# A change to a kernel

A Trainium2 kernel in raw Bass. Each change is traced through the code before it is run; then its result is given, and at the end why.

## The inputs

From the reference program:

~~~python
kernel_name = 'mk_prb_d1_jaxref_r8_ec6bf3'
_drawn_inputs = setup_inputs
def setup_inputs(seed: int=0):
    np.random.seed(seed)
    _w = jnp.asarray
    def _L0_attn_setup():
        import jax, jax.numpy as jnp
        import numpy as np
        import math
        EMB = 128
        HEADS = 16
        B, S = (2, 256)
        key = jax.random.key(seed)
        k_x, k_wq, k_bq, k_wu, k_bu = jax.random.split(key, 5)
        lim = 1.0 / math.sqrt(EMB)
        x = jax.random.normal(k_x, (B, S, EMB), dtype=jnp.float32)
        wq = jax.random.uniform(k_wq, (EMB, EMB), jnp.float32, -lim, lim)
        bq = jax.random.uniform(k_bq, (EMB,), jnp.float32, -lim, lim)
        wu = jax.random.uniform(k_wu, (EMB, EMB), jnp.float32, -lim, lim)
        bu = jax.random.uniform(k_bu, (EMB,), jnp.float32, -lim, lim)
        return {'x': x, 'wq': wq, 'bq': bq, 'wu': wu, 'bu': bu}
    _L0_attn_in = _L0_attn_setup()
    def _L0_ffn_setup():
        import jax, jax.numpy as jnp
        import numpy as np
        D_IN, D_HID = (128, 512)
        def _ternary(key, shape):
            return jax.random.randint(key, shape, -1, 2).astype(jnp.float32)
        def _tlin(x, w, s):
            return jnp.einsum('bsi,oi->bso', x, w) * s
        key = jax.random.key(seed)
        ks = jax.random.split(key, 12)
        inv = lambda fan: 1.0 / np.sqrt(fan).astype(np.float32)
        return {'x': jax.random.normal(ks[0], (4, 256, D_IN), dtype=jnp.float32), 'w1_w': _ternary(ks[1], (D_HID, D_IN)), 'w1_s': jax.random.uniform(ks[2], (D_HID,), dtype=jnp.float32) * inv(D_IN), 'w2_w': _ternary(ks[3], (D_HID, D_IN)), 'w2_s': jax.random.uniform(ks[4], (D_HID,), dtype=jnp.float32) * inv(D_IN), 'h1_w': _ternary(ks[5], (D_HID, D_HID)), 'h1_s': jax.random.uniform(ks[6], (D_HID,), dtype=jnp.float32) * inv(D_HID), 'h2_w': _ternary(ks[7], (D_HID, D_HID)), 'h2_s': jax.random.uniform(ks[8], (D_HID,), dtype=jnp.float32) * inv(D_HID), 'w3_w': _ternary(ks[9], (D_IN, D_HID)), 'w3_s': jax.random.uniform(ks[10], (D_IN,), dtype=jnp.float32) * inv(D_HID)}
    _L0_ffn_in = _L0_ffn_setup()
    _d = {'L0_attn_x': _L0_attn_in['x'], 'L0_attn_wq': _L0_attn_in['wq'], 'L0_attn_bq': _L0_attn_in['bq'], 'L0_attn_wu': _L0_attn_in['wu'], 'L0_attn_bu': _L0_attn_in['bu'], 'L0_ffn_w1_w': _L0_ffn_in['w1_w'], 'L0_ffn_w1_s': _L0_ffn_in['w1_s'], 'L0_ffn_w2_w': _L0_ffn_in['w2_w'], 'L0_ffn_w2_s': _L0_ffn_in['w2_s'], 'L0_ffn_h1_w': _L0_ffn_in['h1_w'], 'L0_ffn_h1_s': _L0_ffn_in['h1_s'], 'L0_ffn_h2_w': _L0_ffn_in['h2_w'], 'L0_ffn_h2_s': _L0_ffn_in['h2_s'], 'L0_ffn_w3_w': _L0_ffn_in['w3_w'], 'L0_ffn_w3_s': _L0_ffn_in['w3_s']}
    _x0 = _d['L0_attn_x']
    _d['L0_attn_x'] = jax.random.normal(jax.random.fold_in(jax.random.key(seed), 1), (32, 256, 128), dtype=_x0.dtype)
    del _x0
    return _d
def setup_inputs(seed=0):
    import zlib
    import numpy as np
    out = dict(_drawn_inputs(seed))
    spreads = {}
    factors = {}
    for name, (base, spread) in spreads.items():
        noise = np.random.default_rng([zlib.crc32(name.encode()), seed]).standard_normal(out[name].shape)
        drawn = base * np.exp(spread * noise) if base else spread * noise
        out[name] = jnp.asarray(drawn.astype(out[name].dtype))
    for name, factor in factors.items():
        out[name] = (out[name] * factor).astype(out[name].dtype)
    return out
~~~

## The kernel

This version passes the check below. Parts that the changes do not touch are left out, as marked.

~~~python
from contextlib import ExitStack
import numpy as np
import concourse.bass as bass
from concourse import mybir
from concourse.alu_op_type import AluOpType as ALU
F32 = mybir.dt.float32
F32R = mybir.dt.float32r
BF16 = mybir.dt.bfloat16
I32 = mybir.dt.int32
ACT = mybir.ActivationFunctionType
AX = mybir.AxisListType
BATCH, SEQ, EMB, HID = 32, 256, 128, 512
TOKENS = BATCH * SEQ
P = 128
HEADS = 16
HD = EMB // HEADS
NJ = EMB // HD
HEAD_TOK = SEQ // NJ
POS = SEQ
EPS = 1e-5
SCORE_SCALE = 1.0 / float(np.sqrt(EMB))
TT = 512
SUB = TT // P
KB = HID // P
PAIRS = TOKENS // (2 * TT)
HF_RING = 4
OPS = 3 * 2 * KB
FF_SLOTS = 3
W1, W2, H1, H2 = 0, HID, 2 * HID, (2 + KB) * HID
W3 = H2 + KB * HID
WQ = W3 + KB * P
WCOLS = WQ + P
AT = 256
NB = AT // HEAD_TOK
A_TILES = TOKENS // AT
COLG = 4
GROUPS = NB // COLG
NBUF = 4
CHUNKS = POS // P
ROWS = 6 * HD
SHIFT_AT = 96
PARTS_OF_KEYS, PARTS_OF_QUERIES = (0, 0, 0, 1, 1, 2), (0, 1, 2, 0, 1, 0)
PV_ROWS = 32
LOADS = ((0, 0, 1), (1, 0, 1), (2, 0, 2), (4, 1, 2)), ((0, 0, 3), (3, 0, 2), (5, 0, 1))
KEYS_LOADED, QUERIES_LOADED = 16 * len(LOADS[0]), 16 * len(LOADS[1])
def block_of(k):
    return COLG * (k % COLG) + k // COLG
def wait_alone(engine, semaphore, value, passed):
    engine.wait_ge(semaphore, value)
    engine.sem_inc(passed, 1)
def feed_forward(nc, io, mem, sem):
# ... lines 52 to 58 left out
    FREE = 2
    def slot_is_free(pe, p, j):
        before, pair = (j - FF_SLOTS, p) if j >= FF_SLOTS else (j - FF_SLOTS + 18, p - 1)
        if before < 8:
            pe.wait_ge(sem["gated"], FREE + 8 * pair + before + 1)
        elif before < 16:
            pe.wait_ge(sem["gelu_full"], 16 + 16 * pair + 2 * (before - 8) + 2)
        else:
            pe.wait_ge(sem["ff_added"], FREE + 2 * pair + before - 16 + 1)
    def h_ready(pe, p, k):
        pe.wait_ge(sem["h_hi_done"], HF_RING + OPS * p + k)
        pe.wait_ge(sem["h_lo_done"], HF_RING + OPS * p + k)
    with nc.Block() as block:
        @block.sync
        def _(sp):
            def load_x(u, pair, first):
                if not first:
                    wait_alone(sp, sem["sub_normed"], 2 * SUB * pair, sem["sp_passed"])
                src = io["x"].rearrange("(n s p) e -> p n s e", p=P, s=SUB)
                if first:
                    src = src[:, u]
                else:
                    src = src[:, bass.ds(2 * pair + u, 1)].rearrange("p o s e -> p (o s) e")
                sp.dma_start(x_nat[:, u], src).then_inc(sem[f"x_loaded{u}"], 16)
            for u in range(2):
                load_x(u, 0, True)
            staged = y_sum[:, TOKENS - WCOLS:]
            for n, (name, at, blocks, cols) in enumerate((("w1", W1, 1, HID), ("w2", W2, 1, HID), ("h1", H1, KB, HID),
                                                          ("h2", H2, KB, HID), ("w3", W3, KB, P), ("wq", WQ, 1, P))):
                to = staged[:, at:at + blocks * cols].rearrange("p (b c) -> p b c", c=cols)
                sp.dma_start(to, io[name].rearrange("(b p) c -> p b c", p=P)).then_inc(sem["w_loaded"], 16)
            wait_alone(sp, sem["w_split"], 2, sem["sp_passed"])
            half = TOKENS // 2
            sp.dma_start(y_sum[:, half:], io["xT"][:, half:]).then_inc(sem["xT_loaded"], 16)
            def store_q(u, pair):
                wait_alone(sp, sem["q_third"], 2 * pair + u + 1, sem["sp_passed"])
                to = io["q_parts"][:, :, bass.ds((2 * pair + u) * TT, TT)].rearrange("c f t -> f c t")
                sp.dma_start(to, q_part[:, u]).then_inc(sem[f"q_stored{u}"], 16)
            for u in range(2):
                store_q(u, 0)
            with sp.Fori(0, PAIRS - 1) as p:
                for u in range(2):
                    load_x(u, p + 1, False)
                for u in range(2):
                    store_q(u, p + 1)
            for u in range(2):
                wait_alone(sp, sem[f"q_stored{u}"], 16 + 16 * PAIRS, sem["sp_passed"])
        @block.gpsimd
        def _(pool):
            pool.dma_start(mem["ident"][:], io["ident"]).then_inc(sem["small_loaded"], 16)
            for n, name in enumerate(("w1s", "w2s", "h1s", "h2s")):
                pool.dma_start(scales[:, n * KB:(n + 1) * KB], io[name]).then_inc(sem["small_loaded"], 16)
            pool.dma_start(scales[:, 4 * KB:4 * KB + 1], io["w3s"]).then_inc(sem["small_loaded"], 16)
            pool.dma_start(bias_q[:], io["bq"]).then_inc(sem["small_loaded"], 16)
            pool.dma_start(y_sum[:, :TOKENS // 4], io["xT"][:, :TOKENS // 4]).then_inc(sem["xT_first"], 16)
            wait_alone(pool, sem["w_split"], 2, sem["pool_passed"])
            pool.dma_start(y_sum[:, TOKENS // 4:TOKENS // 2], io["xT"][:, TOKENS // 4:TOKENS // 2]).then_inc(sem["xT_second"], 16)
            pool.memset(mem["minus_half"][:], -0.5).then_inc(sem["const_set"], 1)
            wait_alone(pool, sem["const_set"], 1, sem["pool_passed"])
            def inverse_deviation(pair):
                wait_alone(pool, sem["var_ready"], pair + 1, sem["pool_passed"])
                nc.gpsimd.tensor_tensor(rstd[:], var_eps[:], mem["minus_half"][:], ALU.pow).then_inc(sem["rstd_ready"], 1)
            def q_remainders(pair):
                for u in range(2):
                    wait_alone(pool, sem["q_first"], 2 * pair + u + 1, sem["pool_passed"])
                    nc.gpsimd.tensor_tensor(q_rest[:, u], q_full[:, u], q_part[:, u, 0], ALU.subtract).then_inc(sem["q_rest_ready"], 1)
                for u in range(2):
                    wait_alone(pool, sem["q_second"], 2 * pair + u + 1, sem["pool_passed"])
                    nc.gpsimd.tensor_tensor(q_part[:, u, 2], q_rest[:, u], q_part[:, u, 1], ALU.subtract).then_inc(sem["q_third"], 1)
            inverse_deviation(0)
            q_remainders(0)
            with pool.Fori(0, PAIRS - 1) as p:
                inverse_deviation(p + 1)
                q_remainders(p + 1)
        @block.vector
        def _(dve):
# ... lines 135 to 140 left out
            dve.wait_ge(sem["w_hi_done"], 1)
            nc.vector.tensor_tensor(w_lo[:], staged, w_hi[:].bitcast(F32), ALU.subtract).then_inc(sem["w_split"], 2)
            dve.wait_ge(sem["w_split"], 2)
            nc.vector.tensor_reduce(out=mem["lo_max"][:], in_=w_lo[:, :WQ].bitcast(F32), axis=AX.X, op=ALU.max,
                                    apply_absolute_value=True).then_inc(sem["lo_max_ready"], 1)
            dve.wait_ge(sem["lo_sum_ready"], 1)
            nc.vector.tensor_scalar(mem["flag"][:], ps_prep[0:1, 0, 0:1], 0.0, None, ALU.not_equal).then_inc(sem["flag_ready"], 1)
            def norm_inputs(pair):
                for u in range(2):
                    dve.wait_ge(sem[f"x_loaded{u}"], 16 * (pair + 1))
                    for s in range(SUB):
                        nc.vector.bn_stats(out=stats[:, u * SUB + s], in_=x_nat[:, u, s]).then_inc(sem["stats_done"], 1)
                for n in range(2 * SUB):
                    if n == 0:
                        wait_alone(dve, sem["stats_done"], 2 * SUB * (pair + 1), sem["dve_passed"])
                    nc.vector.bn_aggr(out=moments[:, n], in_=stats[:, n]).then_inc(sem["moments_done"], 1)
                dve.wait_ge(sem["moments_done"], 2 * SUB * (pair + 1))
                nc.vector.tensor_scalar(var_eps[:], moments[:, :, 1], EPS, None, ALU.add).then_inc(sem["var_ready"], 1)
                dve.wait_ge(sem["rstd_ready"], pair + 1)
                dve.wait_ge(sem["transposed"], 2 + 2 * pair)
                for n in range(2 * SUB):
                    u, s = n // SUB, n % SUB
                    nc.vector.tensor_scalar(xn_nat[:, u, s], x_nat[:, u, s], moments[:, n, 0:1], rstd[:, n:n + 1],
                                            ALU.subtract, ALU.mult).then_inc(sem["sub_normed"], 1)
            def lo_part(p, k, layer, u, b):
                if layer == 0:
                    dve.wait_ge(sem["gated"], FREE + 8 * p + k + 1)
                else:
                    dve.wait_ge(sem["gelu_full"], 16 + 16 * p + (k - 8) + 1)
                dve.wait_ge(sem["h_hi_done"], HF_RING + OPS * p + k + 1)
                nc.vector.tensor_tensor(h_lo[:, layer % 2, u, b], hf[:, k % HF_RING], h_hi[:, layer % 2, u, b].bitcast(F32),
                                        ALU.subtract).then_inc(sem["h_lo_done"], 1)
            def xn_low(pair):
                for u in range(2):
                    dve.wait_ge(sem["xn_hi_done"], 2 * pair + u + 1)
                    nc.vector.tensor_tensor(xn_lo[:, u], ps_prep[:, u], xn_hi[:, u].bitcast(F32), ALU.subtract).then_inc(sem["xn_lo_done"], 1)
            def pair_of_tiles(p, more):
                for u in range(2):
                    for b in range(KB):
# ... lines 180 to 183 left out
                        nc.vector.scalar_tensor_tensor(out=hf[:, k % HF_RING], in0=ps_ff[:, slot, 1], scalar=scales[:, KB + b:KB + b + 1],
                                                       in1=silu_out[:, k % 2], op0=ALU.mult, op1=ALU.mult).then_inc(sem["gated"], 1)
                        lo_part(p, k, 0, u, b)
                if more:
# ... lines 188 to 198 left out
                for u in range(2):
# ... lines 200 to 202 left out
                    nc.vector.scalar_tensor_tensor(out=to, in0=ps_ff[:, slot, 0], scalar=scales[:, 4 * KB:4 * KB + 1], in1=to,
                                                   op0=ALU.mult, op1=ALU.add).then_inc(sem["ff_added"], 1)
            def q_seconds(pair):
                for u in range(2):
                    dve.wait_ge(sem["q_rest_ready"], 2 * pair + u + 1)
                    nc.vector.tensor_copy(q_part[:, u, 1], q_rest[:, u]).then_inc(sem["q_second"], 1)
            norm_inputs(0)
            xn_low(0)
# ... lines 211 to 219 left out
        def _(act):
            act.sem_inc(sem["gelu_full"], 16)
            act.sem_inc(sem["h_hi_done"], HF_RING)
            act.sem_inc(sem["silu_done"], FREE)
            for u in range(2):
                act.sem_inc(sem[f"q_stored{u}"], 16)
            act.wait_ge(sem["w_loaded"], 6 * 16)
            nc.scalar.activation(w_hi[:], y_sum[:, TOKENS - WCOLS:], ACT.Identity).then_inc(sem["w_hi_done"], 1)
            act.wait_ge(sem["small_loaded"], 7 * 16)
            def xn_high(pair):
                for u in range(2):
                    act.wait_ge(sem["transposed"], 2 + 2 * pair + u + 1)
                    nc.scalar.activation(xn_hi[:, u], ps_prep[:, u], ACT.Identity).then_inc(sem["xn_hi_done"], 1)
            def q_out(pair):
                for u in range(2):
                    act.wait_ge(sem["q_product"], 2 * pair + u + 1)
                    act.wait_ge(sem[f"q_stored{u}"], 16 + 16 * pair)
                    nc.scalar.activation(q_full[:, u], ps_prep[:, u], ACT.Identity, bias=bias_q[:, 0:1])
                    nc.scalar.activation(q_part[:, u, 0], ps_prep[:, u], ACT.Identity, bias=bias_q[:, 0:1]).then_inc(sem["q_first"], 1)
            def silu(p, k):
                act.wait_ge(sem["up_done"], 8 * p + k + 1)
                act.wait_ge(sem["gated"], 8 * p + k + 1)
                nc.scalar.activation(silu_out[:, k % 2], ps_ff[:, k % FF_SLOTS, 0], ACT.Silu, scale=scales[:, k % KB:k % KB + 1]).then_inc(sem["silu_done"], 1)
            def high_copy(p, k):
                act.wait_ge(sem["gated"], FREE + 8 * p + k + 1)
                nc.scalar.activation(h_hi[:, 0, k // KB, k % KB], hf[:, k % HF_RING], ACT.Identity).then_inc(sem["h_hi_done"], 1)
            def gelu(p, layer, u, b):
                k = 8 * layer + KB * u + b
                slot = 8 + (k - 8) // 2
                src = ps_ff[:, slot % FF_SLOTS, b % 2]
                s = scales[:, (1 + layer) * KB + b:(1 + layer) * KB + b + 1]
                act.wait_ge(sem["hidden_done"], 16 * p + (k - 8) + 1)
                nc.scalar.activation(h_hi[:, layer % 2, u, b], src, ACT.Gelu, scale=s).then_inc(sem["h_hi_done"], 1)
                act.wait_ge(sem["h_lo_done"], OPS * p + k + 1)
                act.wait_ge(sem["h_hi_done"], OPS * p + k + 1)
                nc.scalar.activation(hf[:, k % HF_RING], src, ACT.Gelu, scale=s).then_inc(sem["gelu_full"], 1)
            def pair_of_tiles(p, more):
                silu(p, 0)
                for k in range(1, 2 * KB):
                    silu(p, k)
                    high_copy(p, k - 1)
                high_copy(p, 2 * KB - 1)
                for u in range(2):
                    for b in range(KB):
                        gelu(p, 1, u, b)
                if more:
                    xn_high(p + 1)
                for u in range(2):
                    for b in range(KB):
                        gelu(p, 2, u, b)
                    if more and u == 0:
                        q_out(p + 1)
            xn_high(0)
            q_out(0)
            with act.Fori(0, PAIRS - 1) as p:
                pair_of_tiles(p, True)
            pair_of_tiles(PAIRS - 1, False)
        @block.tensor
        def _(pe):
# ... lines 279 to 283 left out
            def transposes(pair, first):
                for u in range(2):
                    pe.wait_ge(sem["sub_normed"], 2 * SUB * pair + SUB * (u + 1))
                    if first:
                        pe.wait_ge(sem["flag_ready"], 1)
                    else:
                        pe.wait_ge(sem["q_first"], 2 * pair + u - 1)
                    for s in range(SUB):
                        last = nc.tensor.transpose(ps_prep[:, u, s * P:(s + 1) * P], xn_nat[:, u, s], mem["ident"][:])
                    last.then_inc(sem["transposed"], 1)
            def q_product(pair):
                for u in range(2):
                    pe.wait_ge(sem["xn_hi_done"], 2 * pair + u + 1)
                    pe.wait_ge(sem["xn_lo_done"], 2 * pair + u + 1)
                    terms = [(w, a) for w in (w_hi, w_lo) for a in (xn_hi, xn_lo)]
                    for n, (w, a) in enumerate(terms):
                        last = nc.tensor.matmul(ps_prep[:, u], w[:, WQ:WQ + P], a[:, u], start=(n == 0), stop=(n == len(terms) - 1))
                    last.then_inc(sem["q_product"], 1)
            def up(p, u, parts):
                for b in range(KB):
                    j = KB * u + b
                    slot_is_free(pe, p, j)
                    for half, at in ((0, W1), (1, W2)):
                        terms = [(w, a) for w in parts for a in (xn_hi, xn_lo)]
                        for n, (w, a) in enumerate(terms):
                            last = nc.tensor.matmul(ps_ff[:, j % FF_SLOTS, half], w[:, at + b * P:at + (b + 1) * P], a[:, u],
                                                    start=(n == 0), stop=(n == len(terms) - 1))
                    last.then_inc(sem["up_done"], 1)
            def hidden(p, layer, u, parts):
                at = (None, H1, H2)[layer]
                h_ready(pe, p, 8 * (layer - 1) + KB * (u + 1))
                for b in range(KB):
# ... lines 316 to 318 left out
                    terms = [(w, h, i) for i in range(KB) for w in parts for h in (h_hi, h_lo)]
                    for n, (w, h, i) in enumerate(terms):
                        c = at + i * HID + b * P
                        last = nc.tensor.matmul(ps_ff[:, j % FF_SLOTS, b % 2], w[:, c:c + P], h[:, (layer - 1) % 2, u, i],
                                                start=(n == 0), stop=(n == len(terms) - 1))
                    last.then_inc(sem["hidden_done"], 1)
            def down(p, u, parts):
                j = 16 + u
                slot_is_free(pe, p, j)
                h_ready(pe, p, 16 + KB * (u + 1))
                terms = [(w, h, i) for i in range(KB) for w in parts for h in (h_hi, h_lo)]
                for n, (w, h, i) in enumerate(terms):
                    c = W3 + i * P
                    last = nc.tensor.matmul(ps_ff[:, j % FF_SLOTS, 0], w[:, c:c + P], h[:, 0, u, i],
                                            start=(n == 0), stop=(n == len(terms) - 1))
                last.then_inc(sem["down_done"], 1)
# ... lines 335 to 347 left out
            def all_pairs(parts):
                with pe.Fori(0, PAIRS - 1) as p:
                    pair_of_tiles(p, True, parts)
                pair_of_tiles(PAIRS - 1, False, parts)
# ... lines 352 to 358 left out
FF_SEMS = ("sp_passed pool_passed dve_passed w_loaded w_hi_done w_split lo_max_ready lo_sum_ready flag_ready const_set small_loaded xT_first xT_second "
           "xT_loaded x_loaded0 x_loaded1 stats_done moments_done var_ready rstd_ready sub_normed transposed "
           "xn_hi_done xn_lo_done q_product q_first q_rest_ready q_second q_third q_stored0 q_stored1 up_done silu_done "
           "gated hidden_done gelu_full h_hi_done h_lo_done down_done ff_added").split()
MAX_FREE = EXP_FREE = PV_FREE = PROJ_FREE = Y_FREE = 2
SHIFT_DMAS = 16 * 3 * CHUNKS
STAGE_DMAS = 16 * COLG
class Tile:
    def __init__(self, lap, at):
        self.lap, self.at = lap, at
    def __add__(self, n):
        return Tile(self.lap, self.at + n)
    def number(self):
        return self.lap * NBUF + self.at
    def laps(self, ring):
        return self.lap * (NBUF // ring) + self.at // ring
    def exists(self):
        return not isinstance(self.lap, int) or 0 <= self.number() < A_TILES
    def past(self, n):
        return not isinstance(self.lap, int) or self.number() >= n
def steps(engine, step):
    loops = (A_TILES - 5) // NBUF
    for t in range(-2, 2):
        step(Tile(0, t))
    with engine.Fori(0, loops) as lap:
        for at in range(2, 2 + NBUF):
            step(Tile(lap, at))
    for t in range(2 + NBUF * loops, A_TILES + 2):
        step(Tile(0, t))
def attention(nc, io, mem, sem):
    qk, qq, v_aug, probs = mem["qk"], mem["qq"], mem["v_aug"], mem["probs"]
    ps_max, ps_exp, ps_pv, ps_misc = mem["ps_max"], mem["ps_exp"], mem["ps_pv"], mem["ps_misc"]
    row_max, neg_max, shift_rest, shift_part = mem["row_max"], mem["neg_max"], mem["shift_rest"], mem["shift_part"]
    o_stage, o_feat, y_sum = mem["o_stage"], mem["o_feat"], mem["y_sum"]
    JC = NJ // CHUNKS
    with nc.Block() as block:
        @block.sync
        def _(sp):
            sp.dma_start(mem["pick"][:], io["pick"]).then_inc(sem["b_small"], 16)
            sp.dma_start(mem["wu"][:], io["wu"]).then_inc(sem["b_small"], 16)
            sp.dma_start(mem["bias_u"][:], io["bu"]).then_inc(sem["b_small"], 16)
            def load(n):
                for to, loads, loaded in ((mem["k_raw"][:, n.at % 2], LOADS[0], sem[f"k_loaded{n.at % 2}"]),
                                          (qq[:, n.at % NBUF], LOADS[1], sem[f"q_loaded{n.at % NBUF}"])):
                    for row, part, many in loads:
                        src = io["q_parts"][part:part + many].rearrange("c (d j) t -> (c d) j t", j=NJ)
                        sp.dma_start(to[row * HD:(row + many) * HD], src[:, :, bass.ds(n.number() * AT, AT)]).then_inc(loaded, 16)
            def shift_rows(n):
                cols = bass.ds(n.number() * AT, AT)
                wait_alone(sp, sem["shift_work"], 3 * (n.number() + 1), sem["sp_passed"])
                for c in range(CHUNKS):
                    for part in range(3):
                        to = io["shift_rows"][part, c * JC:(c + 1) * JC, cols].rearrange("j (b t) -> b j t", t=HEAD_TOK)
                        sp.dma_start(to, shift_part[c * NB:(c + 1) * NB, n.at % 2, part].rearrange("b (j t) -> b j t", t=HEAD_TOK)
                                     ).then_inc(sem["shift_stored"], 16)
                wait_alone(sp, sem["shift_stored"], SHIFT_DMAS * (n.number() + 1), sem["sp_passed"])
                sp.dma_start(qq[SHIFT_AT:SHIFT_AT + 3, n.at % NBUF], io["shift_rows"][:, :, cols]).then_inc(sem[f"shift_set{n.at % 2}"], 16)
            def step(t):
                n = t + 3
                if n.exists():
                    if t.past(1):
                        wait_alone(sp, sem["exp_mm"], NB * t.number(), sem["sp_passed"])
                    if n.past(2):
                        wait_alone(sp, sem["keys_ready"], COLG * (t.number() + 2), sem["sp_passed"])
                    load(n)
                if (t + 1).exists():
                    shift_rows(t + 1)
                n = t + -2
                if n.exists():
                    wait_alone(sp, sem["y_done"], Y_FREE + n.number() + 1, sem["sp_passed"])
                    cols = bass.ds(n.number() * AT, AT)
                    sp.dma_start(io["out"][:, cols], y_sum[:, cols]).then_inc(sem["y_stored"], 16)
            wait_alone(sp, sem["rows_set"], 2, sem["sp_passed"])
            load(Tile(0, 0))
            steps(sp, step)
            wait_alone(sp, sem["y_stored"], 16 * A_TILES, sem["sp_passed"])
        @block.gpsimd
        def _(pool):
            pool.memset(v_aug[:].rearrange("p n c v -> p (n c v)"), 0.0).then_inc(sem["v_set"], 1)
            wait_alone(pool, sem["v_set"], 1, sem["pool_passed"])
            pool.memset(v_aug[:, :, :, HD:2 * HD], 1.0).then_inc(sem["v_set"], 1)
            def shift_rows(n):
                b, done = n.at % 2, 3 * n.number()
                wait_alone(pool, sem["shift_first"], n.number() + 1, sem["pool_passed"])
                nc.gpsimd.tensor_tensor(shift_rest[:], neg_max[:], shift_part[:, b, 0], ALU.subtract).then_inc(sem["shift_work"], 1)
                wait_alone(pool, sem["shift_work"], done + 1, sem["pool_passed"])
                nc.gpsimd.tensor_copy(shift_part[:, b, 1], shift_rest[:]).then_inc(sem["shift_work"], 1)
                wait_alone(pool, sem["shift_work"], done + 2, sem["pool_passed"])
                nc.gpsimd.tensor_tensor(shift_part[:, b, 2], shift_rest[:], shift_part[:, b, 1], ALU.subtract).then_inc(sem["shift_work"], 1)
            def to_features(n):
                b = n.at % 2
                wait_alone(pool, sem["pv_out"], PV_FREE + GROUPS * (n.number() + 1), sem["pool_passed"])
                for c in range(COLG):
                    to = io["o_rows"][:, :, bass.ds(n.number() * AT + c * GROUPS * HEAD_TOK, GROUPS * HEAD_TOK)]
                    src = o_stage[PV_ROWS * c:PV_ROWS * c + 2 * HD, b].rearrange("p j s t -> p j (s t)")
                    pool.dma_start(to, src).then_inc(sem[f"o_written{b}"], 16)
                wait_alone(pool, sem[f"o_written{b}"], STAGE_DMAS * (n.laps(2) + 1), sem["pool_passed"])
                wait_alone(pool, sem["projected"], PROJ_FREE + n.number() - 1, sem["pool_passed"])
                cols = bass.ds(n.number() * AT, AT)
                pool.dma_start(o_feat[:, b], io["o_rows"].rearrange("(w d) j t -> (d j) w t", w=2)[:, :, cols]).then_inc(sem[f"o_read{b}"], 16)
            def step(t):
                if (t + 1).exists():
                    shift_rows(t + 1)
                if (t + -1).exists():
                    to_features(t + -1)
            steps(pool, step)
        @block.vector
        def _(dve):
            dve.sem_inc(sem["max_done"], MAX_FREE)
            dve.sem_inc(sem["y_done"], Y_FREE)
            for rows in (slice(32, 64), slice(64, P)):
                dve.memset(qq[rows].rearrange("p n j t -> p (n j t)"), 0.0).then_inc(sem["rows_set"], 1)
            for rows, value in ((slice(32, 64), 0.0), (slice(64, SHIFT_AT), 0.0), (slice(SHIFT_AT, P), 1.0)):
                dve.memset(qk[rows].rearrange("p n b c -> p (n b c)"), value).then_inc(sem["rows_set"], 1)
            dve.wait_ge(sem["b_small"], 3 * 16)
            dve.wait_ge(sem["rows_set"], 5)
            def keys_in_order(n, part):
                if part == 0:
                    dve.wait_ge(sem[f"k_loaded{n.at % 2}"], KEYS_LOADED * (n.laps(2) + 1))
                    if n.past(4):
                        dve.wait_ge(sem["exp_mm"], NB * (n.number() - 3))
                bs = slice(part * NB // 4, (part + 1) * NB // 4)
                src = mem["k_raw"][:, n.at % 2].rearrange("p j (b t) -> p b j t", t=HEAD_TOK)[:, bs]
                nc.vector.tensor_copy(qk[0:ROWS, n.at % NBUF, bs].rearrange("p b (j t) -> p b j t", t=HEAD_TOK), src).then_inc(sem["keys_ready"], 1)
            for part in range(4):
                keys_in_order(Tile(0, 0), part)
            def step(t):
                n, old = t + 2, t + -2
                b = old.at % 2
                for k in range(NB):
                    if n.exists():
                        at = block_of(k)
                        dve.wait_ge(sem["max_mm"], NB * n.number() + k + 1)
                        nc.vector.tensor_reduce(out=row_max[:, n.at % 2, :, at], in_=ps_max[:, k % 2].rearrange("p (c q) -> p c q", q=POS),
                                                axis=AX.X, op=ALU.max).then_inc(sem["max_done"], 1)
                    if k >= 9 and k % 2 and (t + 3).exists():
                        keys_in_order(t + 3, (k - 9) // 2)
                    if old.exists() and k == 3:
                        dve.wait_ge(sem[f"o_read{b}"], 16 * (old.laps(2) + 1))
                        nc.vector.reciprocal(o_feat[:, b, 1], o_feat[:, b, 1]).then_inc(sem["sum_inverted"], 1)
                    if old.exists() and k == 5:
                        dve.wait_ge(sem["sum_inverted"], old.number() + 1)
                        nc.vector.tensor_tensor(o_feat[:, b, 0], o_feat[:, b, 0], o_feat[:, b, 1], ALU.mult).then_inc(sem["o_normed"], 1)
                    if old.exists() and k == 11:
                        dve.wait_ge(sem["projected"], PROJ_FREE + old.number() + 1)
                        to = y_sum[:, bass.ds(old.number() * AT, AT)]
                        nc.vector.scalar_tensor_tensor(out=to, in0=ps_misc[:, (t.at + 1) % 2, 0:AT], scalar=mem["bias_u"][:, 0:1], in1=to,
                                                       op0=ALU.add, op1=ALU.add).then_inc(sem["y_done"], 1)
            steps(dve, step)
        @block.scalar
        def _(act):
            act.sem_inc(sem["exp_done"], EXP_FREE)
            act.sem_inc(sem["pv_out"], PV_FREE)
            act.wait_ge(sem["v_set"], 2)
            def values_out(n):
                act.wait_ge(sem["max_mm"], NB * (n.number() + 1))
                src = ps_misc[:, n.at % 2, 0:NB * CHUNKS * HD].rearrange("p (c v) -> p c v", v=HD)
                nc.scalar.activation(v_aug[:, n.at % NBUF, :, 0:HD], src, ACT.Copy).then_inc(sem["v_done"], 1)
            def shift_out(n):
                b = n.at % 2
                act.wait_ge(sem["max_turned"], n.number() + 1)
                if n.past(1):
                    act.wait_ge(sem["shift_work"], 3 * n.number())
                if n.past(2):
                    act.wait_ge(sem["shift_stored"], SHIFT_DMAS * (n.number() - 1))
                src = ps_misc[0:CHUNKS * NB, (n.at + 0) % 2, 0:P]
                nc.scalar.activation(neg_max[:], src, ACT.Copy, scale=-1.0)
                nc.scalar.activation(shift_part[:, b, 0], src, ACT.Copy, scale=-1.0).then_inc(sem["shift_first"], 1)
            def pv_out(n, s):
                done = GROUPS * n.number() + s
                act.wait_ge(sem["pv_mm"], PV_FREE + done + 1)
                if s == 0 and n.past(2):
                    act.wait_ge(sem[f"o_written{n.at % 2}"], STAGE_DMAS * n.laps(2))
                nc.scalar.activation(o_stage[:, n.at % 2, :, s], ps_pv[:, s % 2, 0:POS].rearrange("p (j t) -> p j t", t=HEAD_TOK),
                                     ACT.Copy).then_inc(sem["pv_out"], 1)
            def step(t):
                for k in range(NB):
                    s = k // COLG
                    if t.exists():
                        act.wait_ge(sem["exp_mm"], NB * t.number() + k + 1)
                        if k % COLG == 0:
                            act.wait_ge(sem["pv_mm"], PV_FREE + GROUPS * t.number() + s - 1)
                        nc.scalar.activation(probs[:, k % (2 * COLG)], ps_exp[:, k % 2], ACT.Exp, scale=SCORE_SCALE).then_inc(sem["exp_done"], 1)
                    if k == 0 and (t + 1).exists():
                        values_out(t + 1)
                    if k == 5 and (t + 1).exists():
                        shift_out(t + 1)
                    if k % COLG == COLG - 1:
                        n = t if s else t + -1
                        if n.exists():
                            pv_out(n, (s - 1) % GROUPS)
            steps(act, step)
        @block.tensor
        def _(pe):
            pe.sem_inc(sem["pv_mm"], PV_FREE)
            pe.sem_inc(sem["projected"], PROJ_FREE)
            pe.wait_ge(sem["b_small"], 3 * 16)
            pe.wait_ge(sem["rows_set"], 5)
            def keys(n, k, c, rows):
                return qk[0:rows, n.at % NBUF, block_of(k), c * P:(c + 1) * P]
            def queries(n, k, rows):
                at = block_of(k) * HEAD_TOK
                return qq[0:rows, n.at % NBUF, :, at:at + HEAD_TOK]
            def scores(n, k, rows, bank, values=None):
                for c in range(CHUNKS):
                    if values is not None:
                        col = (CHUNKS * k + c) * HD
                        nc.tensor.matmul(values[:, col:col + HD], keys(n, k, c, SHIFT_AT), mem["pick"][:], start=True, stop=True)
                    last = nc.tensor.matmul(bank[:, c * POS:(c + 1) * POS], keys(n, k, c, rows), queries(n, k, rows), start=True, stop=True)
                return last
            def weighted_values(n, s, c):
                done = GROUPS * n.number() + s
                if c == 0:
                    pe.wait_ge(sem["exp_done"], EXP_FREE + COLG * (done + 1))
                    pe.wait_ge(sem["pv_out"], PV_FREE + done - 1)
                    if s == 0:
                        pe.wait_ge(sem["v_done"], n.number() + 1)
                for g in range(COLG):
                    k = COLG * s + g
                    last = nc.tensor.matmul(ps_pv[PV_ROWS * g:PV_ROWS * (g + 1), s % 2, 0:POS], v_aug[:, n.at % NBUF, CHUNKS * k + c],
                                            probs[:, k % (2 * COLG), c * POS:(c + 1) * POS], start=(c == 0), stop=(c == CHUNKS - 1))
                if c == CHUNKS - 1:
                    last.then_inc(sem["pv_mm"], 1)
            def step(t):
                n, old = t + 2, t + -2
                for k in range(NB):
                    s = k // COLG
                    if n.exists():
                        if k == 0:
                            pe.wait_ge(sem["keys_ready"], COLG * (n.number() + 1))
                            pe.wait_ge(sem[f"q_loaded{n.at % NBUF}"], QUERIES_LOADED * (n.laps(NBUF) + 1))
                            if t.past(0):
                                pe.wait_ge(sem["shift_first"], t.number() + 1)
                            if t.past(3):
                                pe.wait_ge(sem["y_done"], Y_FREE + t.number() - 2)
                        pe.wait_ge(sem["max_done"], MAX_FREE + NB * n.number() + k - 1)
                        scores(n, k, SHIFT_AT, ps_max[:, k % 2], ps_misc[:, n.at % 2]).then_inc(sem["max_mm"], 1)
                    if k == 4 and (t + 1).exists():
                        pe.wait_ge(sem["max_done"], MAX_FREE + NB * (t.number() + 2))
                        pe.wait_ge(sem["v_done"], t.number() + 2)
                        nc.tensor.transpose(ps_misc[0:CHUNKS * NB, (t.at + 1) % 2, 0:P],
                                            row_max[:, (t.at + 1) % 2].rearrange("p c b -> p (c b)"), mem["ident"][:]).then_inc(sem["max_turned"], 1)
                    if t.exists():
                        if k == 0:
                            pe.wait_ge(sem[f"shift_set{t.at % 2}"], 16 * (t.laps(2) + 1))
                        pe.wait_ge(sem["exp_done"], EXP_FREE + NB * t.number() + k - 1)
                        scores(t, k, P, ps_exp[:, k % 2]).then_inc(sem["exp_mm"], 1)
                    if k == 9 and old.exists():
                        pe.wait_ge(sem["o_normed"], old.number() + 1)
                        if (t + 1).exists():
                            pe.wait_ge(sem["shift_first"], t.number() + 2)
                        nc.tensor.matmul(ps_misc[:, (t.at + 1) % 2, 0:AT], mem["wu"][:], o_feat[:, old.at % 2, 0], start=True, stop=True
                                         ).then_inc(sem["projected"], 1)
                    if k % 2 == 1:
                        m = t if s else t + -1
                        if m.exists():
                            weighted_values(m, (s - 1) % GROUPS, (k % COLG) // 2)
            steps(pe, step)
B_SEMS = ("b_small rows_set v_set k_loaded0 k_loaded1 keys_ready q_loaded0 q_loaded1 q_loaded2 q_loaded3 max_mm max_done max_turned shift_first shift_work "
          "shift_stored shift_set0 shift_set1 exp_mm exp_done pv_mm pv_out v_done o_written0 o_written1 o_read0 o_read1 sum_inverted "
          "o_normed projected y_done y_stored").split()
INPUTS = ("x xT w1 w2 h1 h2 w3 wq wu w1s w2s h1s h2s w3s bq bu ident pick").split()
def build(nc, arrays):
    io = {n: nc.dram_tensor(f"in_{n}", arrays[f"in_{n}"].shape, mybir.dt.from_np(arrays[f"in_{n}"].dtype), kind="ExternalInput").ap()
          for n in INPUTS}
    io["out"] = nc.dram_tensor("out_T", (EMB, TOKENS), F32, kind="ExternalOutput").ap()
    io["q_parts"] = nc.dram_tensor("q_parts", (3, EMB, TOKENS), BF16, kind="Internal").ap()
    io["o_rows"] = nc.dram_tensor("o_rows", (2 * HD, NJ, TOKENS), F32, kind="Internal").ap()
    io["shift_rows"] = nc.dram_tensor("shift_rows", (3, NJ, TOKENS), BF16, kind="Internal").ap()
    with ExitStack() as both:
        def sbuf(stack, name, shape, dtype=F32):
            mem[name] = stack.enter_context(nc.sbuf_tensor(name, shape, dtype))
        def psum(stack, name, shape):
            mem[name] = stack.enter_context(nc.psum_tensor(name, shape, F32))
        mem = {}
        sbuf(both, "y_sum", [P, TOKENS])
        sbuf(both, "ident", [P, P])
        sem = {n: both.enter_context(nc.semaphore(n)) for n in FF_SEMS + B_SEMS}
        with ExitStack() as a:
            for name, shape, dtype in (
                    ("w_hi", [P, WCOLS], F32R), ("w_lo", [P, WCOLS], F32R), ("h_hi", [P, 2, 2, KB, TT], F32R), ("h_lo", [P, 2, 2, KB, TT], F32R),
                    ("hf", [P, HF_RING, TT], F32), ("silu_out", [P, 2, TT], F32), ("x_nat", [P, 2, SUB, P], F32), ("xn_nat", [P, 2, SUB, P], F32),
                    ("xn_hi", [P, 2, TT], F32R), ("xn_lo", [P, 2, TT], F32R), ("q_full", [P, 2, TT], F32), ("q_rest", [P, 2, TT], F32),
                    ("q_part", [P, 2, 3, TT], BF16), ("stats", [P, 2 * SUB, 6], F32), ("moments", [P, 2 * SUB, 2], F32),
                    ("var_eps", [P, 2 * SUB], F32), ("rstd", [P, 2 * SUB], F32), ("minus_half", [P, 2 * SUB], F32),
                    ("scales", [P, 4 * KB + 1], F32), ("bias_q", [P, 1], F32), ("ones", [P, 1], F32), ("lo_max", [P, 1], F32), ("flag", [1, 1], I32)):
                sbuf(a, name, shape, dtype)
            psum(a, "ps_ff", [P, FF_SLOTS, 2, TT])
            psum(a, "ps_prep", [P, 2, TT])
            feed_forward(nc, io, mem, sem)
        with ExitStack() as b:
            for name, shape, dtype in (
                    ("qk", [P, NBUF, NB, POS], BF16), ("k_raw", [ROWS, 2, NJ, AT], BF16), ("qq", [P, NBUF, NJ, AT], BF16), ("v_aug", [P, NBUF, NB * CHUNKS, PV_ROWS], F32),
                    ("probs", [P, 2 * COLG, CHUNKS * POS], F32), ("row_max", [P, 2, CHUNKS, NB], F32), ("neg_max", [CHUNKS * NB, P], F32),
                    ("shift_rest", [CHUNKS * NB, P], F32), ("shift_part", [CHUNKS * NB, 2, 3, P], BF16), ("o_stage", [P, 2, NJ, GROUPS, HEAD_TOK], F32),
                    ("o_feat", [P, 2, 2, AT], F32), ("wu", [P, P], F32), ("bias_u", [P, 1], F32), ("pick", [SHIFT_AT, HD], BF16)):
                sbuf(b, name, shape, dtype)
            psum(b, "ps_max", [P, 2, 512])
            psum(b, "ps_exp", [P, 2, 512])
            psum(b, "ps_pv", [P, 2, 512])
            psum(b, "ps_misc", [P, 2, 512])
            attention(nc, io, mem, sem)
def kernel(L0_attn_x, L0_attn_wq, L0_attn_bq, L0_attn_wu, L0_attn_bu, L0_ffn_w1_w, L0_ffn_w1_s, L0_ffn_w2_w, L0_ffn_w2_s,
           L0_ffn_h1_w, L0_ffn_h1_s, L0_ffn_h2_w, L0_ffn_h2_s, L0_ffn_w3_w, L0_ffn_w3_s):
    import concourse.bacc as bacc
    import ml_dtypes
    from concourse.bass_utils import run_bass_kernel_spmd
    def laid(a):
        return np.ascontiguousarray(np.asarray(a))
    x = laid(L0_attn_x).reshape(TOKENS, EMB)
    order = np.arange(EMB).reshape(NJ, HD).T.ravel()
    pick = np.zeros((SHIFT_AT, HD), ml_dtypes.bfloat16)
    for block, part in enumerate(PARTS_OF_KEYS):
        if part not in PARTS_OF_KEYS[:block]:
            pick[block * HD + np.arange(HD), np.arange(HD)] = 1
    columns = lambda s: laid(np.asarray(s).reshape(-1, P).T)
    arrays = {
# ... lines 676 to 680 left out
        "in_w3s": columns(L0_ffn_w3_s), "in_bq": columns(np.asarray(L0_attn_bq)[order]), "in_bu": columns(L0_attn_bu),
        "in_ident": np.eye(P, dtype=np.float32), "in_pick": pick,
    }
    nc = bacc.Bacc("TRN2", target_bir_lowering=False, num_devices=1)
# ... lines 685 to 688 left out
~~~

## The check

Each version is built for the chip and then run in the instruction-level simulator with its race detector on. The run must end, and the outputs must be finite and agree with the reference within bounds. A version can fail by a data race, a semaphore race, a deadlock, NaN or inf, wrong values, a read of memory that it has not written, or a refusal by the build. The simulator fills memory that was never written with NaN and refuses most reads of bytes that still belong to an earlier tile.

## Change 1, to the kernel above

~~~diff
--- before.py
+++ after.py
@@ -394,10 +394,9 @@
     with nc.Block() as block:
         @block.sync
         def _(sp):
-            sp.dma_start(mem["pick"][:], io["pick"]).then_inc(sem["b_small"], 16)
-            sp.dma_start(mem["wu"][:], io["wu"]).then_inc(sem["b_small"], 16)
-            sp.dma_start(mem["bias_u"][:], io["bu"]).then_inc(sem["b_small"], 16)
             def load(n):
+                if isinstance(n.lap, int) and n.number() < NBUF:
+                    wait_alone(sp, sem["zeros_set"], 2 * (n.number() + 1), sem["sp_passed"])
                 for to, loads, loaded in ((mem["k_raw"][:, n.at % 2], LOADS[0], sem[f"k_loaded{n.at % 2}"]),
                                           (qq[:, n.at % NBUF], LOADS[1], sem[f"q_loaded{n.at % NBUF}"])):
                     for row, part, many in loads:
@@ -428,15 +427,27 @@
                     wait_alone(sp, sem["y_done"], Y_FREE + n.number() + 1, sem["sp_passed"])
                     cols = bass.ds(n.number() * AT, AT)
                     sp.dma_start(io["out"][:, cols], y_sum[:, cols]).then_inc(sem["y_stored"], 16)
-            wait_alone(sp, sem["rows_set"], 2, sem["sp_passed"])
             load(Tile(0, 0))
+            sp.dma_start(mem["pick"][:], io["pick"]).then_inc(sem["b_small"], 16)
+            sp.dma_start(mem["wu"][:], io["wu"]).then_inc(sem["b_small"], 16)
+            sp.dma_start(mem["bias_u"][:], io["bu"]).then_inc(sem["b_small"], 16)
             steps(sp, step)
             wait_alone(sp, sem["y_stored"], 16 * A_TILES, sem["sp_passed"])
         @block.gpsimd
         def _(pool):
+            def zeros_below(n):
+                for i, rows in enumerate((slice(32, 64), slice(64, P))):
+                    pool.memset(qq[rows, n].rearrange("p j t -> p (j t)"), 0.0).then_inc(sem["zeros_set"], 1)
+                    wait_alone(pool, sem["zeros_set"], 2 * n + i + 1, sem["pool_passed"])
+            zeros_below(0)
             pool.memset(v_aug[:].rearrange("p n c v -> p (n c v)"), 0.0).then_inc(sem["v_set"], 1)
             wait_alone(pool, sem["v_set"], 1, sem["pool_passed"])
             pool.memset(v_aug[:, :, :, HD:2 * HD], 1.0).then_inc(sem["v_set"], 1)
+            wait_alone(pool, sem["v_set"], 2, sem["pool_passed"])
+            pool.memset(mem["minus_one"][:], -1.0).then_inc(sem["v_set"], 1)
+            wait_alone(pool, sem["v_set"], 3, sem["pool_passed"])
+            for n in range(1, NBUF):
+                zeros_below(n)
             def shift_rows(n):
                 b, done = n.at % 2, 3 * n.number()
                 wait_alone(pool, sem["shift_first"], n.number() + 1, sem["pool_passed"])
@@ -456,7 +467,15 @@
                 wait_alone(pool, sem["projected"], PROJ_FREE + n.number() - 1, sem["pool_passed"])
                 cols = bass.ds(n.number() * AT, AT)
                 pool.dma_start(o_feat[:, b], io["o_rows"].rearrange("(w d) j t -> (d j) w t", w=2)[:, :, cols]).then_inc(sem[f"o_read{b}"], 16)
+            def divide_by_sum(n):
+                b = n.at % 2
+                wait_alone(pool, sem[f"o_read{b}"], 16 * (n.laps(2) + 1), sem["pool_passed"])
+                nc.gpsimd.tensor_tensor(o_feat[:, b, 1], o_feat[:, b, 1], mem["minus_one"][:], ALU.pow).then_inc(sem["sum_inverted"], 1)
+                wait_alone(pool, sem["sum_inverted"], n.number() + 1, sem["pool_passed"])
+                nc.gpsimd.tensor_tensor(o_feat[:, b, 0], o_feat[:, b, 0], o_feat[:, b, 1], ALU.mult).then_inc(sem["o_normed"], 1)
             def step(t):
+                if (t + -2).exists():
+                    divide_by_sum(t + -2)
                 if (t + 1).exists():
                     shift_rows(t + 1)
                 if (t + -1).exists():
@@ -466,12 +485,11 @@
         def _(dve):
             dve.sem_inc(sem["max_done"], MAX_FREE)
             dve.sem_inc(sem["y_done"], Y_FREE)
-            for rows in (slice(32, 64), slice(64, P)):
-                dve.memset(qq[rows].rearrange("p n j t -> p (n j t)"), 0.0).then_inc(sem["rows_set"], 1)
-            for rows, value in ((slice(32, 64), 0.0), (slice(64, SHIFT_AT), 0.0), (slice(SHIFT_AT, P), 1.0)):
-                dve.memset(qk[rows].rearrange("p n b c -> p (n b c)"), value).then_inc(sem["rows_set"], 1)
-            dve.wait_ge(sem["b_small"], 3 * 16)
-            dve.wait_ge(sem["rows_set"], 5)
+            def ones_below(n):
+                for rows in (slice(32, 64), slice(64, P)):
+                    dve.memset(qk[rows, n].rearrange("p b c -> p (b c)"), 1.0).then_inc(sem["ones_set"], 1)
+            ones_below(0)
+            dve.wait_ge(sem["ones_set"], 2)
             def keys_in_order(n, part):
                 if part == 0:
                     dve.wait_ge(sem[f"k_loaded{n.at % 2}"], KEYS_LOADED * (n.laps(2) + 1))
@@ -482,9 +500,12 @@
                 nc.vector.tensor_copy(qk[0:ROWS, n.at % NBUF, bs].rearrange("p b (j t) -> p b j t", t=HEAD_TOK), src).then_inc(sem["keys_ready"], 1)
             for part in range(4):
                 keys_in_order(Tile(0, 0), part)
+            for n in range(1, NBUF):
+                ones_below(n)
+            dve.wait_ge(sem["ones_set"], 2 * NBUF)
+            dve.wait_ge(sem["b_small"], 3 * 16)
             def step(t):
                 n, old = t + 2, t + -2
-                b = old.at % 2
                 for k in range(NB):
                     if n.exists():
                         at = block_of(k)
@@ -493,12 +514,6 @@
                                                 axis=AX.X, op=ALU.max).then_inc(sem["max_done"], 1)
                     if k >= 9 and k % 2 and (t + 3).exists():
                         keys_in_order(t + 3, (k - 9) // 2)
-                    if old.exists() and k == 3:
-                        dve.wait_ge(sem[f"o_read{b}"], 16 * (old.laps(2) + 1))
-                        nc.vector.reciprocal(o_feat[:, b, 1], o_feat[:, b, 1]).then_inc(sem["sum_inverted"], 1)
-                    if old.exists() and k == 5:
-                        dve.wait_ge(sem["sum_inverted"], old.number() + 1)
-                        nc.vector.tensor_tensor(o_feat[:, b, 0], o_feat[:, b, 0], o_feat[:, b, 1], ALU.mult).then_inc(sem["o_normed"], 1)
                     if old.exists() and k == 11:
                         dve.wait_ge(sem["projected"], PROJ_FREE + old.number() + 1)
                         to = y_sum[:, bass.ds(old.number() * AT, AT)]
@@ -553,7 +568,6 @@
             pe.sem_inc(sem["pv_mm"], PV_FREE)
             pe.sem_inc(sem["projected"], PROJ_FREE)
             pe.wait_ge(sem["b_small"], 3 * 16)
-            pe.wait_ge(sem["rows_set"], 5)
             def keys(n, k, c, rows):
                 return qk[0:rows, n.at % NBUF, block_of(k), c * P:(c + 1) * P]
             def queries(n, k, rows):
@@ -585,6 +599,8 @@
                     s = k // COLG
                     if n.exists():
                         if k == 0:
+                            if isinstance(n.lap, int) and n.number() < NBUF:
+                                pe.wait_ge(sem["ones_set"], 2 * (n.number() + 1))
                             pe.wait_ge(sem["keys_ready"], COLG * (n.number() + 1))
                             pe.wait_ge(sem[f"q_loaded{n.at % NBUF}"], QUERIES_LOADED * (n.laps(NBUF) + 1))
                             if t.past(0):
@@ -614,9 +630,9 @@
                         if m.exists():
                             weighted_values(m, (s - 1) % GROUPS, (k % COLG) // 2)
             steps(pe, step)
-B_SEMS = ("b_small rows_set v_set k_loaded0 k_loaded1 keys_ready q_loaded0 q_loaded1 q_loaded2 q_loaded3 max_mm max_done max_turned shift_first shift_work "
-          "shift_stored shift_set0 shift_set1 exp_mm exp_done pv_mm pv_out v_done o_written0 o_written1 o_read0 o_read1 sum_inverted "
-          "o_normed projected y_done y_stored").split()
+B_SEMS = ("b_small ones_set zeros_set v_set k_loaded0 k_loaded1 keys_ready q_loaded0 q_loaded1 q_loaded2 q_loaded3 max_mm max_done max_turned shift_first shift_work "
+          "shift_stored shift_set0 shift_set1 exp_mm exp_done pv_mm pv_out v_done o_written0 o_written1 o_read0 o_read1 "
+          "sum_inverted o_normed projected y_done y_stored").split()
 INPUTS = ("x xT w1 w2 h1 h2 w3 wq wu w1s w2s h1s h2s w3s bq bu ident pick").split()
 def build(nc, arrays):
     io = {n: nc.dram_tensor(f"in_{n}", arrays[f"in_{n}"].shape, mybir.dt.from_np(arrays[f"in_{n}"].dtype), kind="ExternalInput").ap()
@@ -651,7 +667,7 @@
                     ("qk", [P, NBUF, NB, POS], BF16), ("k_raw", [ROWS, 2, NJ, AT], BF16), ("qq", [P, NBUF, NJ, AT], BF16), ("v_aug", [P, NBUF, NB * CHUNKS, PV_ROWS], F32),
                     ("probs", [P, 2 * COLG, CHUNKS * POS], F32), ("row_max", [P, 2, CHUNKS, NB], F32), ("neg_max", [CHUNKS * NB, P], F32),
                     ("shift_rest", [CHUNKS * NB, P], F32), ("shift_part", [CHUNKS * NB, 2, 3, P], BF16), ("o_stage", [P, 2, NJ, GROUPS, HEAD_TOK], F32),
-                    ("o_feat", [P, 2, 2, AT], F32), ("wu", [P, P], F32), ("bias_u", [P, 1], F32), ("pick", [SHIFT_AT, HD], BF16)):
+                    ("o_feat", [P, 2, 2, AT], F32), ("minus_one", [P, AT], F32), ("wu", [P, P], F32), ("bias_u", [P, 1], F32), ("pick", [SHIFT_AT, HD], BF16)):
                 sbuf(b, name, shape, dtype)
             psum(b, "ps_max", [P, 2, 512])
             psum(b, "ps_exp", [P, 2, 512])
~~~

### Trace

1. The diff, in order.
 - SP: the `b_small` DMAs move behind `load(Tile(0, 0))`; `load` gains a wait on `zeros_set` for tiles 0 to 3; the `rows_set` wait goes.
 - Pool start: `zeros_below(n)` memsets `qq[32:64]` and `qq[64:128]` per slot; `minus_one` is filled and `v_set` reaches 3.
 - Pool loop: `divide_by_sum(t-2)` heads each step, working on `o_feat` with `o_read`, `sum_inverted` and `o_normed`.
 - DVE start: `ones_below` fills `qk[32:128]` per slot with 1.0, counted in `ones_set`.
 - DVE loop: the reciprocal (k == 3) and multiply (k == 5) go.
 - PE: the `rows_set` wait becomes a `ones_set` wait for n < 4.
 - Names: `rows_set` is replaced by `ones_set` and `zeros_set`. SBUF gains `minus_one`, [P, 256] F32, 1 KiB.

2. Constants: HEAD_TOK = 16, NB = 16, A_TILES = 32, GROUPS = 4, `loops` = 27 // 4 = 6. Steps are t = -2..1, then the loop over 2..25, then 26..33.

3. Are the `qq` zeros in place before they are read? Pool counts 1, 2, ..., 8, waiting after each memset. SP waits 2, 4, 6, 8 before loading tiles 0, 1, 2, 3 (`n = t + 3` gives 1 to 3 for t = -2..0). The load rewrites rows 32:48 after the memset. PE then waits `q_loaded`, so the rows that no load writes are ordered through SP. The shift DMA into rows 96:99 follows on SP. Ordered at every link.

4. Do ones instead of zeros in `qk` rows 48:96 alter values? In score products they meet `qq` rows 48:96, which are 0. In the value product they meet `pick`, whose ones lie in blocks 0, 3 and 5, all below row 48. Rows 96:99 keep the needed ones. Results are unchanged.

5. `ones_below(0)` precedes `dve.wait_ge(sem["ones_set"], 2)`, and the copies into `qk[0:48]` follow. Slots 1 to 3 are filled before the wait for 8, ahead of `steps`. PE waits 2, 4, 6, 8 for n = 0..3 (t = -2..1). All increments come from DVE, which the Trainium skill calls strict FIFO. The counts match.

6. `minus_one`: memset, `v_set` 3 and Pool's own wait all precede its first read. ACT waits `v_set` >= 2, which only the first two ordered increments can meet first. Pool already runs a `tensor_tensor` with `ALU.pow` on F32 SBUF for `rstd`, so the operand kinds are legal. A positive sum to the power -1 is the reciprocal.

7. Data flow in `divide_by_sum(n)`: it waits `o_read` for 16 per lap, then pow, then a wait on `sum_inverted`, then the multiply, then `o_normed`. `to_features(n+2)` refills the same half only after `projected` >= 2 + n + 1, that is, tile n's matmul, which itself waited `o_normed`. `o_feat` is safe in both directions.

8. Can Pool's new order deadlock? At step t, `divide_by_sum(t-2)` needs the DMA that Pool issued at the end of step t-1. `shift_rows(t+1)` needs ACT at k == 5, which needs the PE transpose at k == 4; PE waits for `o_normed` only at k == 9. No cycle appears. The last divide is tile 31 at t = 33.

9. The removed DVE blocks also carried an ordering: `o_normed(old)` came from DVE at k == 5 of step t, so PE's wait at k == 9 implied that every earlier DVE instruction was done. That includes the `scalar_tensor_tensor` reads of `ps_misc`. Now `o_normed` comes from Pool. Does anything else order those reads before PE's next write to the bank?
 The write is `nc.tensor.matmul(ps_misc[:, (t.at + 1) % 2, 0:AT], ...)`. The same bank was last read by DVE at step t-2, k == 11, for tile t-4.

10. Middle trip, t = 10, bank 1, prior read of tile 6 at step 8. At step 9, n = 11 exists and PE waits `y_done` >= Y_FREE + 7, that is, tiles 0..6. Covered.
 At t = 30, bank 1, prior read is tile 26. Step 29 has n = 31 and waits Y_FREE + 27, tiles 0..26. Covered.
 At t = 31, bank 0, prior read is tile 27, DVE step 29, k == 11. At step 30, k == 4, PE waits `max_done` >= 2 + 16 * 32, whose last increment comes from DVE step 29, k == 15, later in the FIFO. Covered.

11. Step t = 32: the matmul for tile 30 writes bank 33 % 2 = 1. DVE read that bank for tile 28 at step 30, k == 11 (31 % 2 = 1). The `y_done` wait stands under `if n.exists()`; n = 32 at step 30 and n = 33 at step 31 do not exist, so the last such wait covers tile 26. The k == 4 `max_done` wait last runs at t = 30 and reaches only DVE step 29. `if (t + 1).exists()` is false, so `shift_first` is not waited for.

12. Could a longer chain close it? Pool's `o_normed` for tile 30 depends on `o_read0`, on `o_written0`, on ACT's `pv_out`, and on `projected` >= 2 + 29, which PE itself raises for tile 28. ACT waits on `exp_mm`, `pv_mm` and `o_written`; its earlier `max_mm` and `max_turned` waits are on PE, and its earlier `shift_work` and `shift_stored` waits are on Pool and on SP's DMAs. None needs DVE's read of tile 28. SP waits `y_done` at step 30 for tile 28 after `shift_rows(31)`, and signals no engine afterwards except through output stores that only SP waits for. DVE has no increments after step 29 except `y_done`. So DVE's read of `ps_misc` bank 1 (tile 28) and PE's write of it (tile 30) are unordered.

13. Step 33 repeats this on bank 0: the matmul of tile 31 against DVE's read for tile 29 at step 31. The old version closed both, because DVE's multiply for tiles 30 and 31 came after those reads in its queue.

14. Space: about 161 KiB per partition in the attention phase, well under the 208 KiB usable. Semaphores rise by one, to under 80.

15. Weighing: start-up, values, `o_feat` and deadlock all close. The open fault is the write-after-read on `ps_misc` in the last two steps. In time the read probably finishes long before the write, so values would likely come out right, yet no semaphore orders the pair and it is there on every run. The Trainium skill's PSUM page asks for semaphore guards by bank. The forecast is a data race reported between the PE matmul and the DVE read of `ps_misc`.

Verdict before the run: it fails with a data race (chance of passing: 10 in 100).

### Result

The version failed with a data race.

~~~text
PsumBankConflict: PSUM bank conflict (core 0): PE WRITE(ps_misc) and the earlier DVE READ(ps_misc) both use PSUM bank 7, partitions 0-31, and nothing orders them: the earlier instruction is DVE instruction #1185 and engine PE is only synchronized with DVE instructions through #1184.
Prior Instruction I-4153 : DVE TensorScalarPtr wait:S[projected]>=31 out=[dt.float32@y_sum_set+7168:[[8192, 128], [1, 256]]] in=[dt.float32@ps_misc_set+512:[[1024, 128], [1, 256]], dt.float32@bias_u_set:[[1, 128], [1, 1]], dt.float32@y_sum_set+7168:[[8192, 128], [1, 256]]] op0=AluOpType.add reverse0=False op1=AluOpType.add reverse1=False apply_transpose=False is_tensor_scalar_addr=False is_scalar_tensor_tensor=True is_tensor_tensor_scan=False negate_second_output=False  update:S[y_done]++1
Current Instruction I-7543 :  PE Matmult wait:S[o_normed]>=31 out=[dt.float32@ps_misc_set+512:[[1024, 128], [1, 256]]] in=[dt.float32@o_feat_set:[[1024, 128], [1, 256]], dt.float32@wu_set:[[128, 128], [1, 128]]] start_tensor_calc=True stop_tensor_calc=True tile_size=(128, 128) tile_position=(0, 0)  update:S[projected]++1
~~~

## Trying a fix

Steps 9, 11 and 12 found this. DVE #1185, with `projected` >= 31 and `y_sum` offset 7168, reads tile 28; the PE matmul with `o_normed` >= 31 is tile 30's. PE needs `y_done` >= `Y_FREE` + 29; one wait there also mends step 13's bank.

~~~diff
--- before.py
+++ after.py
@@ -622,4 +622,5 @@
                     if k == 9 and old.exists():
                         pe.wait_ge(sem["o_normed"], old.number() + 1)
+                        pe.wait_ge(sem["y_done"], Y_FREE + old.number() - 1)
                         if (t + 1).exists():
                             pe.wait_ge(sem["shift_first"], t.number() + 2)
~~~

For tile 30 the wait asks for 31, the value that tile 28's DVE read raises; for tile 31 it asks for 32, tile 29's. Tiles 0 and 1 ask for 1 and 2, met by the initial increment. DVE raises the awaited count from step t-2 work that PE issued earlier, so no cycle forms. Other DVE reads near the end have waits on `max_done`. The remaining risk is a hidden fault in the moved start-up or Pool work. Chance of passing: 88 in 100.

The patched version passed the check.

The run confirms that one wait gives the check all the order it lacked; both tail pairs share that line. It does not show a chip's behaviour, since the patched version was not run on one. The patch cures the fault and keeps the whole change. It binds only for tiles 30 and 31, because earlier waits already cover the rest.

## Why change 1 failed

The deciding rule, which the message applies to bank 7, partitions 0-31, is that two engines' uses of one PSUM bank in the same 32-partition quadrant must be ordered. Before the change, the DVE's own `o_normed` increment followed its older `ps_misc` reads in one queue and so protected them. The Trainium skill's PSUM page says that a real overlap raises `PSUM_COLLISION`. The DVE read becomes ready two steps of the code before the PE write, so an overlap is probably unlikely, though nothing forbids it; this was not run on a chip.

The trace in hindsight. The forecast was right. Step 9 decided it by asking what order left with the removed DVE blocks; steps 11 and 12 then found the pair that the message prints. Recounted, step 10 holds: its waits cover t = 10, 30 and 31. Step 13's second pair, tile 31 against tile 29 on half 0, is a real gap that the message does not reach; the patched version closes it, since its wait there is 2 + 31 - 1 = 32, covering tiles 0 to 29.

To carry over. When work moves to another engine together with its semaphore increment, list what the old engine's queue order proved to each waiter, and test every reuse of memory that this order protected, PSUM banks included, in the last steps too, where waits under `exists()` conditions drop out.
